# A change to a kernel

A Trainium2 kernel in raw Bass. Each change is traced through the code before it is run; then its result is given, and at the end why.

## The inputs

From the reference program:

~~~python
kernel_name = 'mk_adaln_d2_jaxref_r8_fe24c0'
~~~

The reference program's inputs, by name, type and shape:

~~~text
L0_attn_x: float32 [4, 1024, 128]
L0_attn_W_attn: float32 [128, 384]
L0_attn_b_attn: float32 [384]
L0_attn_W_proj: float32 [128, 128]
L0_attn_b_proj: float32 [128]
L0_ffn_gate_w: float32 [8, 128]
L0_ffn_experts_gate_up: float32 [8, 352, 128]
L0_ffn_experts_down: float32 [8, 128, 176]
L0_ffn_shared_gate_w: float32 [352, 128]
L0_ffn_shared_up_w: float32 [352, 128]
L0_ffn_shared_down_w: float32 [128, 352]
L0_ffn_shared_expert_gate_w: float32 [1, 128]
L0_c: float32 [4, 128]
L0_wmod: float32 [128, 768]
L1_attn_in_W: float32 [128, 128]
L1_attn_in_b: float32 [128]
L1_attn_log_dt: float32 [128]
L1_attn_C: float32 [128, 32, 2]
L1_attn_log_A_real: float32 [128, 32]
L1_attn_A_imag: float32 [128, 32]
L1_attn_D_skip: float32 [128]
L1_attn_glu_W: float32 [256, 128]
L1_attn_glu_b: float32 [256]
L1_attn_out_W: float32 [128, 128]
L1_attn_out_b: float32 [128]
L1_ffn_Wg: float32 [8, 128]
L1_ffn_W1: float32 [8, 352, 128]
L1_ffn_W2: float32 [8, 352, 128]
L1_ffn_W3: float32 [8, 128, 352]
L1_c: float32 [4, 128]
L1_wmod: float32 [128, 768]
~~~

## The kernel

This version passes the check below. Parts that the changes do not touch are left out, as marked.

~~~python
from contextlib import ExitStack
import numpy as np
import concourse.bass as bass
from concourse import mybir
F32 = mybir.dt.float32
BF16 = mybir.dt.bfloat16
U32 = mybir.dt.uint32
ALU = mybir.AluOpType
ACT = mybir.ActivationFunctionType
AX = mybir.AxisListType
P = 128
NB, T, C = 4, 1024, 128
TOK = NB * T
NT = TOK // P
TPB = T // P
ST = 512
NH, HD = 16, 8
HQ = 4
# ... lines 19 to 21 left out
KR = TERMS * HD
# ... lines 23 to 35 left out
def after(eng, sem, n):
    if not (isinstance(n, int) and n <= 0):
        eng.wait_ge(sem, n)
# ... lines 39 to 50 left out
    def __init__(self, eng, sem, base=0):
        self.eng, self.sem, self.base, self.n = eng, sem, base, 0
# ... lines 53 to 60 left out
        ins = v.bn_stats(st[:, u, :], x[:, u, :])
# ... lines 62 to 72 left out
        ins = v.bn_stats(st[:, t, :], w.x[:, t, :])
# ... lines 74 to 83 left out
        sb = lambda n, s, t=F32: ctx.enter_context(nc.sbuf_tensor(n, s, t))
        ps = lambda n, s, t=F32: ctx.enter_context(nc.psum_tensor(n, s, t))
        sem = lambda n: semaphore_of(nc, ctx, n)
# ... lines 87 to 130 left out
            def _(pool):
                pool.memset(w.empty[:], 0.0).then_inc(zero_set, 1)
                pool.memset(spare[:], 0.0).then_inc(zero_set, 1)
                pool.wait_ge(zero_set, 2)
                for k, rows in enumerate((w.empty, spare)):
                    pool.iota(rows[:, :, C:C + 1].bitcast(U32), pattern=[[P, NE], [0, 1]], base=2 * TOK + k * NE * P,
                              channel_multiplier=1).then_inc(zero_set, 1)
            @block.scalar
            def _(act):
                act.wait_ge(c_in, 64)
                nc.scalar.activation(csS[:], csT[:], ACT.Silu).then_inc(silu_done, 1)
                act.wait_ge(st_step, 8)
                nc.scalar.activation(w.t1[:], w.t1[:], ACT.Sqrt).then_inc(root_done, 1)
                s4_exponentials(act)
# ... lines 145 to 193 left out
            def _(pe):
                pe.wait_ge(silu_done, 1)
                for l in range(2):
                    for j in range(6):
                        ins = nc.tensor.matmul(mps[:, l, j, :], wm[:, l, j * C:(j + 1) * C], csS[:, l, :], start=True, stop=True)
                ins.then_inc(cols_ps, 1)
                pe.wait_ge(cols_done, 1)
                for rnd, comps in enumerate(((2, 5), (3, 4), (0, 1))):
                    pe.wait_ge(gate_out, rnd)
                    for l in range(2):
                        for a, j in enumerate(comps):
                            for b in range(NB):
                                ins = nc.tensor.matmul(gps[:, 2 * l + a, b, :], csB[:, l * NB + b, :], wm[:, l, j * C:(j + 1) * C],
                                                       start=True, stop=True)
                    ins.then_inc(gate_ps, 1)
                pe.wait_ge(perm_done, 1)
                for a in range(2):
                    ins = nc.tensor.transpose(pb[:, 2 * a:2 * a + 2], bperm[:, a, :], w.ident[0:2, 0:2])
                ins.then_inc(bias_ps, 1)
                s4_transposes(pe)
def qkv_phase(nc, w, d):
    with ExitStack() as ctx:
        sb = lambda n, s, t=F32: ctx.enter_context(nc.sbuf_tensor(n, s, t))
        ps = lambda n, s, t=F32: ctx.enter_context(nc.psum_tensor(n, s, t))
        sem = lambda n: semaphore_of(nc, ctx, n)
# ... lines 219 to 231 left out
        NS = 2 * NB
        with nc.Block() as block:
# ... lines 234 to 290 left out
            def _(pe):
                def project(b, u):
                    s = 2 * b + u
                    pe.wait_ge(h_done, s + 1)
                    for n in range(4):
                        after(pe, qk_out, 4 * (s - 1) + n + 1)
                        nc.tensor.matmul(pq[:, n, :], w.wqk[:, n, :], hT[u][:], start=True, stop=True).then_inc(qk_ps, 1)
                    after(pe, v_out, s - 1)
                    for j in range(4):
                        ins = nc.tensor.matmul(pv[:, u, j * C:(j + 1) * C], hT[u][:, j * C:(j + 1) * C],
                                               w.wqkv[:, 2 * C:3 * C], start=True, stop=True)
                    ins.then_inc(v_ps, 1)
                def transpose(b, u):
                    s = 2 * b + u
                    pe.wait_ge(norm_done, s + 1)
                    after(pe, h_done, s - 1)
                    for j in range(4):
                        ins = nc.tensor.transpose(pT[:, u, j * C:(j + 1) * C], xn[u][:, j, :], w.ident[:])
                    ins.then_inc(tr_done, 1)
                staged(pe, NS, (1, project), (0, transpose))
            @block.sync
            def _(sp):
                def store(b, u):
                    s = 2 * b + u
                    for n, ready in enumerate((hi_done, mid_done, lo_done)):
                        sp.wait_ge(ready, s + 1)
                        dst = d.qk[:, :, n].rearrange("s b c t -> b c s t")[bass.ds(b, 1), :, :, u * ST:(u + 1) * ST][0]
                        sp.dma_start(dst, term[u][n][:]).then_inc(stored[u], 16)
                for b in range(4):
                    for s in range(2):
                        src = bass.AP(d.onesb.tensor, d.onesb.offset, [[PAIR, 2], [1, PAIR]])
                        sp.dma_start(w.qk[b][64 * s + KR:64 * s + KR + 2, 1].rearrange("p x t -> p (x t)"), src).then_inc(w.ones_in, 16)
                def first_loads(b, u):
                    if b == 1 and u == 0:
                        for half in range(2):
                            sp.wait_ge(stored[half], 16 * 3)
                    if b > 0 and 2 * b + u < 6:
                        load_quad(sp, w, d, 2 * b + u - 2)
                staged(sp, NS, (0, store), (0, first_loads))
                for u in range(2):
                    sp.wait_ge(stored[u], NB * 16 * 3)
# ... lines 332 to 342 left out
OPENING = [0, 3]
# ... lines 344 to 346 left out
PBUF = [0, 1, 2, 3, 0, 1, 2, 0, 1, 3]
# ... lines 348 to 355 left out
NTI = len(TITEMS)
LAST = [max(m for m, units in enumerate(TITEMS) if any(c == cc for cc, u in units)) for c in range(NCH)]
# ... lines 358 to 362 left out
NS = len(SITEMS)
# ... lines 364 to 367 left out
def _ring():
    before = [("s", 0, n) for n in range(NS)] + [("s", 1, 0), ("s", 1, 1), (MAXT, 0, 0), ("s", 1, 2)]
    out = {(t, m): [] for t in range(NQUAD + 1) for m in range(NTI)}
    for t in range(1, NQUAD):
        for n in range(3 if t == 1 else 0, NS):
            at = place_of(t, n)
            out[at // NTI, at % NTI].append(("s", t, n))
        at = place_of(t, NS - 1) + 3
# ... lines 376 to 387 left out
PAIR = 2 * T
def load_quad(sp, w, d, t):
    b, quad, buf = t // NQ, t % NQ, w.qk[t % 4]
    row = 0
    for n, rows in enumerate((3, 2, 1)):
        for side, term, step in ((0, n, 0), (1, 0, C * T)):
            for s in range(2):
                at = b * (3 * C * T) + quad * (HD * HQ * T) + (side * NB * 3 + term) * (C * T) + s * PAIR
                src = bass.AP(d.qk.tensor, at, [[step, rows], [HQ * T, HD], [1, PAIR]])
                lo = 64 * s + row * HD
                sp.dma_start(buf[lo:lo + rows * HD, side].rearrange("p x t -> p (x t)"), src).then_inc(w.qk_in[t % 4], 16)
        row += rows
def attention_phase(nc, w, d):
    with ExitStack() as ctx:
        sb = lambda n, s, t=F32: ctx.enter_context(nc.sbuf_tensor(n, s, t))
        ps = lambda n, s, t=F32: ctx.enter_context(nc.psum_tensor(n, s, t))
        sem = lambda n: semaphore_of(nc, ctx, n)
# ... lines 405 to 438 left out
        with nc.Block() as block:
# ... lines 440 to 473 left out
            def _(sp):
                def max_to_rows(t):
                    sp.wait_ge(s_free, MAX_AT[t])
                    for s in range(2):
                        for r in range(2):
                            at = 64 * s + KR + r
                            sp.dma_start(qk[t % 4][at:at + 1, 0].rearrange("o x (k q) -> o (x k) q", k=TPB),
                                         mrow[t % 2][16 * s:16 * s + 16, r, :]).then_inc(m_in[t % 4], 16)
                max_to_rows(0)
                for t in range(NQUAD):
                    if t + 1 < NQUAD:
                        max_to_rows(t + 1)
                    if t + 4 < NQUAD:
                        sp.wait_ge(t_ready, NTI * (t + 1))
                        load_quad(sp, w, d, t + 4)
            @block.tensor
            def _(pe):
# ... lines 491 to 497 left out
                def s_item(t, n):
# ... lines 499 to 503 left out
                    for at, x in enumerate(heads):
                        for s in range(2):
                            lo = 64 * s
                            ins = nc.tensor.matmul(out[:, s, at * wd:(at + 1) * wd], qk[t % 4][lo:lo + KR, 0, x, i * P:(i + 1) * P],
                                                   qk[t % 4][lo:lo + KR, 1, x, c0:c0 + wd], start=True, stop=not diag,
                                                   skip_group_check=True, tile_position=(lo, 0))
                        for u in range(2 * diag):
                            for s in range(2):
                                lo = 64 * s
                                ins = nc.tensor.matmul(out[:, s, (at + 1) * wd - P + 64 * u:(at + 1) * wd], w.half[lo:lo + 64, 0, u, :],
                                                       w.half[lo:lo + 64, 1, u, 64 * u:], start=False, stop=u == 1,
                                                       skip_group_check=True, tile_position=(lo, 0))
# ... lines 516 to 534 left out
                def scores(t, m):
# ... lines 536 to 539 left out
                    for bank, (c, u) in enumerate(TITEMS[m]):
                        s, x = UNITS[u]
                        lo = 64 * s
                        for j, q0, n, col in CHUNKS[c][1]:
                            ins = nc.tensor.matmul(slot_of(t, m)[:, bank, col:col + n], qk[t % 4][lo:lo + KR + 2, 1, x, j * P:(j + 1) * P],
                                                   qk[t % 4][lo:lo + KR + 2, 0, x, q0:q0 + n], start=True, stop=True,
                                                   skip_group_check=True, tile_position=(lo, 0))
# ... lines 547 to 565 left out
                def after_item(t, m):
                    for c in range(NCH):
                        at = NTI * t + m - LAST[c] - (4 if c in OPENING else 3)
# ... lines 569 to 581 left out
            def _(act):
                def o_copy(t, half):
                    act.wait_ge(pv_done, NCH * t + HALF_END[half] + 1)
                    nc.scalar.copy(osb[half][:], ops[:]).then_inc(o_out, 1)
                for t in range(NQUAD):
                    for m, units in enumerate(TITEMS):
                        c, u = units[0]
                        n = WIDTH[c]
                        for cc, uu in units:
                            if uu == 0:
                                after(act, pv_done, pv_before(t, cc))
                        act.wait_ge(t_ready, NTI * t + m + 1)
                        at = PBUF[c] * HQ + u
                        nc.scalar.activation(prob[:, at:at + len(units), 0:n], slot_of(t, m)[:, :, 0:n], ACT.Exp,
                                             scale=float(HD) ** -0.5).then_inc(exp_done, 1)
                        if m == 3 and t > 0:
                            o_copy(t - 1, 1)
                        if m == 11:
                            o_copy(t, 0)
                o_copy(NQUAD - 1, 1)
            @block.vector
            def _(dve):
# ... lines 604 to 610 left out
                def s_item(t, n):
                    i, c0, wd, heads = SITEMS[n]
                    src = ready()[:, :, 0:len(heads) * wd].rearrange("p s (x k) -> p s x k", k=wd)
# ... lines 614 to 620 left out
                def max_item(t):
                    src = ready()[0:HQ * TPB, 0, 0:P]
                    nc.vector.tensor_copy(mrow[t % 2][:, 0, :], src).then_inc(max_hi, 1)
                    dve.wait_ge(max_hi, t + 1)
                    freed(nc.vector.tensor_tensor(mrow[t % 2][:, 1, :], src, mrow[t % 2][:, 0, :], ALU.subtract))
                def o_item(t, half):
                    src = ready()[:, 0].rearrange("p (x h e) -> p x h e", x=4, h=HQ)
                    nc.vector.reciprocal(rec[half][:], src[:, :, :, HD]).then_inc(rec_done, 1)
                    dve.wait_ge(rec_done, 2 * t + half + 1)
                    dst = w.y[:, t, half * 4:half * 4 + 4, :]
# ... lines 631 to 646 left out
        sb = lambda n, s, t=F32: ctx.enter_context(nc.sbuf_tensor(n, s, t))
        ps = lambda n, s, t=F32: ctx.enter_context(nc.psum_tensor(n, s, t))
        sem = lambda n: semaphore_of(nc, ctx, n)
# ... lines 650 to 657 left out
            def _(act):
                def rows(b, u):
                    after(act, y_tr, 2 * b + u - 1)
                    yb = w.y[:].rearrange("p (b q) k c -> p b k q c", q=NQ)[:, bass.ds(b, 1), u * 4:u * 4 + 4, :, :]
                    for j in range(4):
                        ins = nc.scalar.copy(ys[u][:, j, :].rearrange("p (q c) -> p q c", q=NQ), yb[:, 0, j])
                    ins.then_inc(y_in, 1)
                staged(act, 2 * NB, (0, rows))
            @block.tensor
            def _(pe):
                def transpose(b, u):
                    s = 2 * b + u
                    pe.wait_ge(y_in, s + 1)
                    after(pe, y_T, s - 1)
                    for j in range(4):
                        ins = nc.tensor.transpose(pT[:, u, j * C:(j + 1) * C], ys[u][:, j, :], w.ident[:])
                    ins.then_inc(y_tr, 1)
                def project(b, u):
                    s = 2 * b + u
                    pe.wait_ge(y_T, s + 1)
                    after(pe, x_done, s - 1)
                    for j in range(4):
                        ins = nc.tensor.matmul(po[:, u, j * C:(j + 1) * C], yT[u][:, j * C:(j + 1) * C], w.wo[:], start=True, stop=True)
                    ins.then_inc(o_ps, 1)
                staged(pe, 2 * NB, (0, transpose), (1, project))
            @block.vector
            def _(dve):
                def transposed(b, u):
                    s = 2 * b + u
                    dve.wait_ge(y_tr, s + 1)
                    after(dve, o_ps, s - 1)
                    nc.vector.tensor_copy(yT[u][:], pT[:, u, :]).then_inc(y_T, 1)
                def residual(b, u):
                    s = 2 * b + u
                    dve.wait_ge(o_ps, s + 1)
                    link = Chain(dve, o_step, s)
                    g4 = w.gate[:, 0, bass.ds(b, 1), :].to_broadcast([P, 4, C])
                    link(nc.vector.tensor_tensor(o[u][:], po[:, u, :].rearrange("p (j c) -> p j c", j=4), g4, ALU.mult))
                    xs = w.x[:, bass.ds(b * TPB + u * 4, 4), :]
                    nc.vector.tensor_tensor(xs, xs, o[u][:], ALU.add).then_inc(x_done, 1)
                staged(dve, 2 * NB, (0, transposed), (1, residual))
NE = 8
SI = 352
# ... lines 701 to 703 left out
LAG = 2
RTILES = NT + 1
EMPTY = NE * RTILES
XROWS = (EMPTY + NE) * P
# ... lines 708 to 710 left out
def weights_parts(nc, w, d, layer, ctx, banks_of, freed):
    I = (176, 352)[layer]
# ... lines 713 to 715 left out
    sb = lambda n, s, t=F32: ctx.enter_context(nc.sbuf_tensor(f"{n}_w{layer}", s, t))
    sem = lambda n: semaphore_of(nc, ctx, f"{n}_w{layer}")
# ... lines 718 to 725 left out
    def load(sp, e):
# ... lines 727 to 737 left out
        else:
            for k, src in enumerate(srcs):
                sp.dma_start(rows[u][:, k], src.rearrange("(n p) c -> p n c", p=R)).then_inc(w_in[u], 16)
        sp.dma_start(dn[u][:, 0:dn_src.shape[1]], dn_src).then_inc(w_in[u], 16)
    def transposes(pe, e):
# ... lines 743 to 745 left out
        up, bank = banks_of(e)
# ... lines 747 to 758 left out
    def copies(act, e):
        nk, width = (2, SI) if e == NE else (NK, I)
        act.wait_ge(w_tr, place(e) + 1)
        up, bank = banks_of(e)
# ... lines 763 to 765 left out
        dst, cs = w.shd if e == NE else w.down[:, e], chunks_of(width)
        full = [m for m, cw in enumerate(cs) if cw == cs[0]]
        ins = nc.scalar.copy(dst[0:cs[0], 0:len(full), :], bank[0:cs[0], 0:len(full) * C].rearrange("p (m c) -> p m c", c=C))
# ... lines 769 to 776 left out
def route_parts(nc, w, d, layer, ctx, bank):
    NR = NE + 1 if layer == 0 else NE
    cols = chunks_of(SI)
# ... lines 780 to 783 left out
    sb = lambda n, s, t=F32: ctx.enter_context(nc.sbuf_tensor(f"{n}_{layer}", s, t))
    sem = lambda n: semaphore_of(nc, ctx, f"{n}_{layer}")
# ... lines 786 to 850 left out
    def sync_part(sp):
# ... lines 852 to 859 left out
        for e in range(NE):
            at = sp.value_load(w.tail[0:1, e:e + 1], min_val=0, max_val=XROWS - P)
            sp.dma_start(d.xg[layer][bass.ds(at, P), :], w.empty[:, e]).then_inc(tails_out, 16)
# ... lines 863 to 877 left out
    def vector_part(dve):
        link = Chain(dve, r_step)
# ... lines 880 to 883 left out
        def rows(b):
            dve.wait_ge(root_done, b + 1)
            link(v.reciprocal(w.rstd[:, tiles_of(b)], w.t1[:, tiles_of(b)]))
            for u in range(2):
# ... lines 888 to 894 left out
                v.tensor_tensor(h, h, w.modr[:, 2 * layer, b:b + 1, :].to_broadcast([P, 4, C]), ALU.add).then_inc(h_done, 1)
        def experts_of(b):
# ... lines 897 to 903 left out
            if layer == 0:
                v.tensor_tensor(ex[:, s, :], top[:, s, :], top[:, s, 0:1].to_broadcast([P, TPB, 8]), ALU.subtract).then_inc(sub_done, 1)
# ... lines 906 to 921 left out
        def places(b):
# ... lines 923 to 934 left out
            v.tensor_tensor(row[:], rank_ps.rearrange("p (e t) -> p e t", e=NE),
                            first_row[:].rearrange("p (e o) -> p e o", o=1).to_broadcast([P, NE, TPB]), ALU.add).then_inc(ranked, 1)
# ... lines 937 to 1002 left out
    def scalar_part(act):
# ... lines 1004 to 1006 left out
        def transposed(s):
            act.wait_ge(tr_done, s + 1)
            after(act, lg_ps, s - HB + 1)
            nc.scalar.copy(hT[:, s % HB, :], pT).then_inc(hT_done, 1)
        def second_copy(b):
            act.wait_ge(h_done, 2 * b + 2)
            nc.scalar.copy(w.h[1][:, tiles_of(b), 0:C], w.h[0][:, tiles_of(b), 0:C]).then_inc(h_kept, 1)
# ... lines 1014 to 1059 left out
    def tensor_part(pe):
# ... lines 1061 to 1067 left out
        def logits(s):
# ... lines 1069 to 1071 left out
            for j in range(4):
                at = (4 * u + j) * NR
# ... lines 1074 to 1136 left out
def experts_parts(nc, w, d, layer, ctx, bank, routed):
    cols = chunks_of((176, 352)[layer])
    M = len(cols)
    WST = 3
    sb = lambda n, s, t=F32: ctx.enter_context(nc.sbuf_tensor(f"{n}_{layer}", s, t))
    sem = lambda n: semaphore_of(nc, ctx, f"{n}_{layer}")
# ... lines 1143 to 1161 left out
    def expert_reader(eng):
        words = {}
        def expert(n):
            at = n + LAG
# ... lines 1166 to 1169 left out
    def sync_part(sp):
        sp.wait_ge(routed.tables_set, 2)
        for k in range(2):
            sp.wait_ge(w.scattered[layer][k], 16 * NT)
        rows = d.xg[layer].rearrange("(i p) c -> i p c", p=P)
        for n in range(NSLOT):
            after(sp, y_done, n - UN + 1)
            at = sp.value_load(w.tile_row[0:1, n:n + 1], min_val=0, max_val=EMPTY + NE - 1)
            sp.dma_start(xt[n % UN][:], rows[bass.ds(at, 1)][0]).then_inc(x_in[n % UN], 16)
# ... lines 1179 to 1184 left out
    def scalar_part(act):
        expert = expert_reader(act)
        def x_copy(n):
            act.wait_ge(in_ps, n + 1)
            after(act, up_ps, n - 3)
            nc.scalar.copy(xT[n % 4][:], pT[n % 2]).then_inc(in_T, 1)
        def lay_up(n):
            after(act, up_ps, n - WST + 1)
            e = expert(n)
            nc.scalar.copy(up_at[n % WST][:, M * P:M * P + 352], w.up[:, bass.ds(e, 1)][:, 0, 1, :]).then_inc(up_laid, 1)
# ... lines 1195 to 1217 left out
    def vector_part(dve):
# ... lines 1219 to 1236 left out
        def gated(b):
            of_batch = w.sh[:, b * TPB:(b + 1) * TPB, :]
            nc.vector.tensor_tensor(of_batch, of_batch, w.gate[:, 1, b:b + 1, :].to_broadcast([P, TPB, C]), ALU.mult).then_inc(sh_gated, 1)
# ... lines 1240 to 1304 left out
def combine_parts(nc, w, d, layer, ctx):
    sb = lambda n, s, t=F32: ctx.enter_context(nc.sbuf_tensor(f"{n}_{layer}", s, t))
    sem = lambda n: semaphore_of(nc, ctx, f"{n}_{layer}")
# ... lines 1308 to 1311 left out
    def sync_part(sp):
        for u in range(UN):
            sp.wait_ge(w.y_out[layer][u], 16 * (NSLOT // UN))
        for s in range(2 * NB):
            u = s % 4
            after(sp, x_done, s - 3)
            for k in range(2):
                at = k * TOK + s * ST
                sp.dma_start(gat[k][u], d.yk[at:at + ST, :].rearrange("(j p) c -> p j c", p=P)).then_inc(got[u], 16)
    def vector_part(dve):
        v = nc.vector
        link = Chain(dve, c_step)
# ... lines 1324 to 1351 left out
def layer_phase(nc, w, d, layer):
    with ExitStack() as ctx:
        bank = ctx.enter_context(nc.psum_tensor(f"banks_{layer}", [P, 8, ST], F32))
# ... lines 1355 to 1359 left out
            def _(sp):
                routed.sync(sp)
                experts.sync(sp)
                combined.sync(sp)
            @block.gpsimd
            def _(pool):
                routed.gpsimd(pool)
                experts.gpsimd(pool)
            @block.vector
            def _(dve):
                routed.vector(dve)
                experts.vector(dve)
                combined.vector(dve)
            @block.scalar
            def _(act):
                routed.scalar(act)
                experts.scalar(act)
                combined.scalar(act)
            @block.tensor
            def _(pe):
                routed.tensor(pe)
                experts.tensor(pe)
NSTATE = 32
R_, PH_, CR_, CI_, DR_, DI_ = range(6)
CG = P // NSTATE
NG = C // CG
LW = P + 1
GI = 4
# ... lines 1388 to 1390 left out
    m.u_all = w.v[:].rearrange("p a b c -> p (a b c)").rearrange("p (c t) -> p c t", t=NT)
# ... lines 1392 to 1394 left out
def s4_coefficient_parts(nc, d, m, ctx):
    glub, inb, outb, dskip = m.glub, m.inb, m.outb, m.dskip
    sb = lambda n, s, t=F32: ctx.enter_context(nc.sbuf_tensor(n, s, t))
    ps = lambda n, s, t=F32: ctx.enter_context(nc.psum_tensor(n, s, t))
    sem = lambda n: semaphore_of(nc, ctx, n)
# ... lines 1400 to 1417 left out
    def loads(sp):
        srcs = [d.in_W, d.glu_W[0:C], d.glu_W[C:2 * C], d.out_W]
        for k, src in enumerate(srcs):
            sp.dma_start(wsrc[:, k, :], src).then_inc(s_in, 16)
# ... lines 1422 to 1425 left out
        with nc.allow_non_contiguous_dma(reason="vectors as columns"):
            sp.dma_start(ldt[:], col(d.log_dt)).then_inc(s_in, 16)
            for g in range(GI):
                sp.dma_start(dskip[g * NSTATE:g * NSTATE + CG, :],
                             d.D_skip.rearrange("(n g c) -> g c n", g=GI, c=CG)[g]).then_inc(s_in, 16)
            for k in range(2):
                sp.dma_start(glub[:, k:k + 1], col(d.glu_b[k * C:(k + 1) * C])).then_inc(s_in, 16)
        sp.dma_start(inb[:], d.in_b.rearrange("(o c) -> o c", o=1).to_broadcast([P, C])).then_inc(s_in, 16)
        sp.dma_start(outb[:], d.out_b.rearrange("(o c) -> o c", o=1).to_broadcast([P, C])).then_inc(s_in, 16)
        sp.wait_ge(z_done, 1)
        sp.dma_start(d.coef.rearrange("a (h n) -> h a n", n=NSTATE), co[:]).then_inc(co_out, 16)
# ... lines 1437 to 1456 left out
    def coefficients(dve):
        v = nc.vector
        link = Chain(dve, c_step)
# ... lines 1460 to 1484 left out
        cmul(co[:, CR_, :], co[:, CI_, :], cc[:, :, 0], cc[:, :, 1], zz[:, 1, :], zz[:, 0, :])
        v.tensor_scalar(zz[:, 2, :], ea[:], -1.0, None, ALU.mult)
        link(v.tensor_scalar(zz[:, 3, :], raw[:, 1, :], -1.0, None, ALU.mult))
        cmul(zz[:, 0, :], zz[:, 1, :], co[:, CR_, :], co[:, CI_, :], zz[:, 2, :], zz[:, 3, :])
        link(v.tensor_scalar(den[:], den[:], 2.0, None, ALU.mult))
        v.tensor_tensor(co[:, CR_, :], zz[:, 0, :], den[:], ALU.mult)
        v.tensor_tensor(co[:, CI_, :], zz[:, 1, :], den[:], ALU.mult).then_inc(z_done, 1)
    def results(dve):
# ... lines 1493 to 1498 left out
        v.tensor_copy(m.cols[:], pc[:].rearrange("p (a g) -> p a g", a=6))
    return loads, transposes, exponentials, coefficients, results
def s4_core(nc, w, d, m):
    cols, dskip, inT, inb, u_all, h = m.cols, m.dskip, m.inT, m.inb, m.u_all, m.h_keep
    NI = NG // GI
    CI = GI * CG
    with ExitStack() as ctx:
        sb = lambda n, s, t=F32: ctx.enter_context(nc.sbuf_tensor(n, s, t))
        sem = lambda n: semaphore_of(nc, ctx, n)
        powr = sb("powr", [P, 2, NG, LW])
        arena = sb("arena", [P, 2, NG * LW])
        vr = sb("vr", [P, NI, 2, GI, P])
        cdiag = sb("cdiag", [P, NG, 2, NSTATE])
        s_all, h_all = sb("s_all", [P, TPB, NG, 2, NB]), sb("h_all", [P, TPB, NG, 2, NB])
        q = sb("hq", [P, 2, NG, 2, NB])
        zk = sb("zk", [P, P])
        half_pi, ones = sb("half_pi", [P, 1]), sb("ones_row", [1, P])
        bank = ctx.enter_context(nc.psum_tensor("s4_banks", [P, 8, ST], F32))
        rnd, mag = (arena[:, k].rearrange("p (g l) -> p g l", l=LW) for k in range(2))
        matrix = lambda x, at: x[:, at:at + CI * P].rearrange("p (c l) -> p c l", l=P)
        flat, vflat = arena[:].rearrange("p a x -> p (a x)"), vr[:].rearrange("p n a g l -> p (n a g l)")
        low = [matrix(flat, u * CI * P) for u in range(4)]
# ... lines 1521 to 1538 stand in the diff
        by_l = w.iota[:, 0:LW].rearrange("p (o l) -> p o l", o=1).to_broadcast([P, NG, LW])
        by_g = lambda a: cols[:, a, :].rearrange("p (g o) -> p g o", o=1).to_broadcast([P, NG, LW])
        with nc.Block() as block:
            @block.sync
            def _(sp):
                def matrix_in(n):
                    src = bass.AP(d.kpad.tensor, n * (CI * 2 * P) + 1, [[1, P], [2 * P, CI], [1, P]])
                    sp.dma_start(tz[n], src).then_inc(tz_in[n], 16)
                sp.wait_ge(k_done, 1)
                sp.dma_start(d.kpad[:, 0:P], zk[:]).then_inc(k_stored, 16)
                for g in range(GI):
                    sp.dma_start(d.kpad.rearrange("(n g c) l -> g c n l", g=GI, c=CG)[g, :, :, P:2 * P],
                                 k_all[g * NSTATE:g * NSTATE + CG, :, :]).then_inc(k_stored, 16)
                sp.wait_ge(k_stored, 16 * (1 + GI))
# ... lines 1553 to 1555 left out
                sp.wait_ge(s_ps, NI)
# ... lines 1557 to 1561 left out
                for n in range(NI):
                    sp.wait_ge(y_out, n + 1)
                    dst = bass.AP(d.yt.tensor, n * (CI * TOK), [[P, P], [CG * TOK, GI], [1, P]])
                    sp.dma_start(dst, yl[n % 2]).then_inc(y_st[n % 2], 16)
                for u in range(2):
                    sp.wait_ge(y_st[u], 16 * (NI // 2))
            @block.vector
            def _(dve):
                v = nc.vector
                link = Chain(dve, i_step)
                def rows(s):
                    b, t0 = s // 2, 4 * s
                    for t in range(t0, t0 + 4):
                        ins = v.tensor_scalar(h[:, t, :], w.x[:, t, :], w.mean[:, t:t + 1], w.rstd[:, t:t + 1], ALU.subtract, ALU.mult)
                    link(ins)
                    hs = h[:, t0:t0 + 4, :]
                    link(v.tensor_tensor(hs, hs, w.moda[:, 1, b:b + 1, :].to_broadcast([P, 4, C]), ALU.mult))
# ... lines 1579 to 1591 stand in the diff
                step(v.tensor_tensor(powr[:, 1], by_l, by_g(PH_), ALU.mult))
                step(v.tensor_scalar(rnd, powr[:, 1], ROUND, ROUND, ALU.add, ALU.subtract))
                v.tensor_tensor(powr[:, 1], powr[:, 1], rnd, ALU.subtract).then_inc(phase_done, 1)
                step(v.memset(cdiag[:], 0.0))
                for c in range(CG):
                    r = slice(c * NSTATE, (c + 1) * NSTATE)
                    v.tensor_copy(cdiag[r, :, 0, c], cols[r, CR_, :])
                    ins = v.tensor_scalar(cdiag[r, :, 1, c], cols[r, CI_, :], -1.0, None, ALU.mult)
                ins.then_inc(diag_done, 1)
                for s in range(3):
                    rows(s)
                dve.wait_ge(size_done, 1)
                for a in range(2):
                    dve.wait_ge(sin_done, a + 1)
                    v.tensor_tensor(powr[:, 1 - a], powr[:, 1 - a], mag, ALU.mult).then_inc(powers_done, 1)
                for s in range(3, 2 * NB):
                    rows(s)
                dve.wait_ge(k_out, NI)
                for g in range(GI):
                    r = slice(g * NSTATE, g * NSTATE + CG)
                    v.tensor_tensor(k_all[r, :, 0], k_all[r, :, 0], dskip[r, :], ALU.add)
                v.memset(zk[:], 0.0).then_inc(k_done, 1)
                for n in range(NI):
                    states_out(n)
                dve.wait_ge(s_out, NI)
                link = Chain(dve, r_step)
                dve.wait_ge(k_stored, 16 * (1 + GI))
                link(v.memset(h_all[:, 0], 0.0))
                for t in range(1, TPB):
                    hp = h_all[:, t - 1].rearrange("p g a b -> p g (a b)")
                    for k, a in enumerate((DR_, DI_)):
                        cb = cols[:, a, :].rearrange("p (g o) -> p g o", o=1).to_broadcast([P, NG, 2 * NB])
                        ins = v.tensor_tensor(q[:, k].rearrange("p g a b -> p g (a b)"), hp, cb, ALU.mult)
                    link(ins)
# ... lines 1626 to 1642 stand in the diff
                    hb = h[:, b * TPB:(b + 1) * TPB, :]
# ... lines 1644 to 1655 stand in the diff
                    act.wait_ge(tr_done, s + 1)
                    after(act, u_ps, s - 1)
                    nc.scalar.copy(hT[s % 2], bank[:, s % 2, :]).then_inc(hT_done, 1)
                def inputs_out(s):
                    act.wait_ge(u_ps, s + 1)
                    dst = u_all.rearrange("p c t -> p t c")[:, 4 * s:4 * s + 4, :]
                    nc.scalar.copy(dst, bank[:, 2 + s % 2, :].rearrange("p (j c) -> p j c", j=4)).then_inc(u_out, 1)
                def powers_out(n):
                    act.wait_ge(v_ps, n + 1)
                    for a in range(2):
                        ins = nc.scalar.copy(vr[:, n, a], bank[:, 4 + a, :].rearrange("p (g l) -> p g l", g=GI))
                    ins.then_inc(v_out, 1)
# ... lines 1668 to 1679 stand in the diff
                    nc.scalar.activation(yl[n % 2], bank[:, (4 + n) % 8, :].rearrange("p (g l) -> p g l", g=GI), ACT.Gelu).then_inc(y_out, 1)
                for g in range(NG):
                    ins = nc.scalar.activation(mag[:, g, :], w.iota[:, 0:LW], ACT.Exp, scale=cols[:, R_, g:g + 1])
                ins.then_inc(size_done, 1)
                act.wait_ge(phase_done, 1)
                nc.scalar.activation(powr[:, 0], powr[:, 1], ACT.Abs).then_inc(phase_done, 1)
                act.wait_ge(phase_done, 2)
                nc.scalar.activation(powr[:, 1], powr[:, 1], ACT.Sin, scale=TWO_PI).then_inc(sin_done, 1)
                nc.scalar.activation(powr[:, 0], powr[:, 0], ACT.Sin, scale=-TWO_PI, bias=half_pi[:]).then_inc(sin_done, 1)
                transposed(0)
# ... lines 1690 to 1693 left out
                inputs_out(2)
                powers_out(0)
                for i in range(3):
                    powers_out(2 * i + 1)
                    transposed(3 + i)
                    powers_out(2 * i + 2)
                    inputs_out(3 + i)
                powers_out(7)
                for i in range(2):
                    transposed(6 + i)
# ... lines 1704 to 1717 stand in the diff
                    pe.wait_ge(h_done, s + 1)
                    after(pe, hT_done, s - 1)
                    for j in range(4):
                        ins = nc.tensor.matmul(bank[:, s % 2, j * C:(j + 1) * C], h[:, 4 * s + j, :], w.flip[:], start=True, stop=True)
                    ins.then_inc(tr_done, 1)
                def project(s):
                    pe.wait_ge(hT_done, s + 1)
                    after(pe, u_out, s - 1)
                    out = bank[:, 2 + s % 2, :]
                    nc.tensor.matmul(out, ones[:], inb[0:1, :].rearrange("p (o c) -> p o c", o=1).to_broadcast([1, 4, C]), start=True, stop=False,
                                     skip_group_check=True)
                    for j in range(4):
                        ins = nc.tensor.matmul(out[:, j * C:(j + 1) * C], hT[s % 2][:, j * C:(j + 1) * C], inT[:], start=False, stop=True,
                                               skip_group_check=True)
                    ins.then_inc(u_ps, 1)
                def powers(n):
                    pe.wait_ge(powers_done, 2)
                    after(pe, v_out, n)
                    for a in range(2):
                        for g in range(GI):
                            ins = nc.tensor.transpose(bank[:, 4 + a, g * P:(g + 1) * P], powr[:, a, n * GI + g, 0:P], w.ident[:])
                    ins.then_inc(v_ps, 1)
                def kernel(n):
                    pe.wait_ge(diag_done, 1)
                    after(pe, k_out, n - 1)
                    for a in range(2):
                        for g in range(GI):
                            ins = nc.tensor.matmul(bank[g * NSTATE:(g + 1) * NSTATE, 6 + n % 2, 0:P], cdiag[:, n * GI + g, a, :],
                                                   powr[:, a, n * GI + g, 0:P], start=a == 0, stop=a == 1, skip_group_check=True,
                                                   tile_position=(0, g * NSTATE))
# ... lines 1748 to 1759 stand in the diff
                    for g in range(GI):
                        for c in range(CG):
                            ins = nc.tensor.matmul(bank[c * NT:(c + 1) * NT, (4 + n) % 8, g * P:(g + 1) * P], u_all[:, n * CI + g * CG + c, :],
                                                   tz[n][:, g * CG + c, :], start=g == 0, stop=False, skip_group_check=True,
# ... lines 1764 to 1774 stand in the diff
                project(0)
                transpose(2)
                project(1)
                project(2)
                powers(0)
                for i in range(3):
                    powers(2 * i + 1)
                    transpose(3 + i)
                    powers(2 * i + 2)
                    project(3 + i)
# ... lines 1785 to 1791 left out
                for n in range(NI):
                    states(n)
                pe.wait_ge(k_out, NI)
                for n in range(4):
                    local_part(n)
                pe.wait_ge(s_out, NI)
                for n in range(4, NI):
# ... lines 1799 to 1804 left out
        sb = lambda n, s, t=F32: ctx.enter_context(nc.sbuf_tensor(n, s, t))
        ps = lambda n, s, t=F32: ctx.enter_context(nc.psum_tensor(n, s, t))
        sem = lambda n: semaphore_of(nc, ctx, n)
# ... lines 1808 to 1817 left out
            def _(sp):
                def load(b, u):
                    s = 2 * b + u
                    after(sp, z_ps, s - 1)
                    sp.dma_start(yT[u][:], d.yt[:, bass.ds(s * ST, ST)]).then_inc(y_in[u], 16)
                staged(sp, 2 * NB, (0, load))
            @block.tensor
            def _(pe):
                def gates(b, u):
                    s = 2 * b + u
                    pe.wait_ge(y_in[u], 16 * b + 16)
                    after(pe, y2_done, s - 1)
                    for k in range(2):
                        ins = nc.tensor.matmul(pz[:, 2 * u + k, :], gluT[:, k, :], yT[u][:], start=True, stop=True)
                    ins.then_inc(z_ps, 1)
                def project(b, u):
                    s = 2 * b + u
                    pe.wait_ge(y2_done, s + 1)
                    after(pe, o_step, s)
                    for j in range(4):
                        ins = nc.tensor.matmul(po[:, u, j * C:(j + 1) * C], y2[u][:, j * C:(j + 1) * C], outT[:], start=True, stop=True)
                    ins.then_inc(o_ps, 1)
                staged(pe, 2 * NB, (0, gates), (1, project))
            @block.scalar
            def _(act):
                def sigmoid(b, u):
                    s = 2 * b + u
                    act.wait_ge(z_ps, s + 1)
                    after(act, y2_done, s - 1)
                    nc.scalar.activation(sig[u][:], pz[:, 2 * u + 1, :], ACT.Sigmoid, bias=glub[:, 1:2]).then_inc(sg_done, 1)
                staged(act, 2 * NB, (0, sigmoid))
            @block.vector
            def _(dve):
                v = nc.vector
                def gated(b, u):
                    s = 2 * b + u
                    dve.wait_ge(sg_done, s + 1)
                    after(dve, o_ps, s - 1)
                    v.scalar_tensor_tensor(out=y2[u][:], in0=pz[:, 2 * u, :], scalar=glub[:, 0:1], in1=sig[u][:],
                                           op0=ALU.add, op1=ALU.mult).then_inc(y2_done, 1)
                def residual(b, u):
                    s = 2 * b + u
                    dve.wait_ge(o_ps, s + 1)
                    link = Chain(dve, o_step, s)
                    link(v.tensor_tensor(o[u][:], po[:, u, :].rearrange("p (j c) -> p j c", j=4),
                                         w.gate[:, 2, bass.ds(b, 1), :].to_broadcast([P, 4, C]), ALU.mult))
                    xs = w.x[:, bass.ds(b * TPB + u * 4, 4), :]
                    v.tensor_tensor(xs, xs, o[u][:], ALU.add).then_inc(x_done, 1)
                staged(dve, 2 * NB, (0, gated), (1, residual))
def program(nc, d):
    d.qk = nc.dram_tensor("qk", [2, NB, 3, C, T], BF16, kind="Internal").ap()
# ... lines 1869 to 1871 left out
    d.yt = nc.dram_tensor("yt", [C, TOK], F32, kind="Internal").ap()
    d.kpad = nc.dram_tensor("kpad", [C, 2 * P], F32, kind="Internal").ap()
    w = Work()
    with ExitStack() as ctx:
        sb = lambda n, shape, t=F32: ctx.enter_context(nc.sbuf_tensor(n, shape, t))
# ... lines 1877 to 1898 left out
        m.cols = sb("cols", [P, 6, NG])
        operands = ExitStack()
        w.qk = [operands.enter_context(nc.sbuf_tensor(f"qk{b}", [P, 2, 2, T], BF16)) for b in range(4)]
# ... lines 1902 to 1939 left out
def _constants():
    bf16 = mybir.dt.np(BF16)
    at = np.arange(P)
# ... lines 1943 to 1973 left out
~~~

## The check

Each version is built for the chip and then run in the instruction-level simulator with its race detector on. The run must end, and the outputs must be finite and agree with the reference within bounds. A version can fail by a data race, a semaphore race, a deadlock, NaN or inf, wrong values, a read of memory that it has not written, or a refusal by the build. The simulator fills memory that was never written with NaN and refuses most reads of bytes that still belong to an earlier tile.

## Change 1, to the kernel above

~~~diff
--- before.py
+++ after.py
@@ -1521,18 +1521,17 @@
         tz = low + [matrix(vflat, (2 + u) * CI * P) for u in range(2)] + low[0:2]
         qc = vflat[:, 0:4 * NG * NT].rearrange("p (k g t) -> p k g t", k=4, g=NG)
         h_c = cdiag
-        hflat, sflat = h_all[:].rearrange("p t g a b -> p (t g a b)"), s_all[:].rearrange("p t g a b -> p (t g a b)")
+        hflat = h_all[:].rearrange("p t g a b -> p (t g a b)")
         hT = [hflat[:, u * ST:(u + 1) * ST] for u in range(2)]
         k_all = hflat[:, 2 * ST:4 * ST].rearrange("p (n l) -> p n l", l=P)
         yl = [hflat[:, u * ST:(u + 1) * ST].rearrange("p (g l) -> p g l", g=GI) for u in range(2)]
-        hd = [sflat[:, u * 2 * ST:(u + 1) * 2 * ST].rearrange("p (g a c t) -> p g a c t", g=GI, a=2, c=CG) for u in range(2)]
         p_step, i_step, r_step, o_step = sem("p_step"), sem("i_step"), sem("r_step4"), sem("o_step4")
         phase_done, size_done, sin_done, powers_done, diag_done = (sem("phase_done"), sem("size_done"), sem("ssin_done"),
                                                                   sem("powers_done"), sem("diag_done"))
         h_done, tr_done, hT_done, u_ps, u_out = (sem("sh_done"), sem("str_done"), sem("shT_done"), sem("u_ps"), sem("u_out"))
         v_ps, v_out, k_ps, k_out, k_done, k_stored = (sem("v_ps4"), sem("v_out4"), sem("k_ps"), sem("k_out"), sem("k_done"),
                                                      sem("k_stored"))
-        scanned, s_ps, s_out, hc_done, z_set, hd_done = sem("scanned"), sem("s_ps4"), sem("s_out4"), sem("hc_done"), sem("z_set"), sem("hd_done")
+        s_ps, s_out, hc_done = sem("s_ps4"), sem("s_out4"), sem("hc_done")
         tz_in = [sem(f"tz_in{n}") for n in range(NI)]
         t_ps, y_ps, y_out = sem("t_ps"), sem("y_ps"), sem("y_out4")
         y_st = [sem(f"y_st{u}") for u in range(2)]
@@ -1579,13 +1578,9 @@
                     v.tensor_tensor(hs, hs, w.moda[:, 0, b:b + 1, :].to_broadcast([P, 4, C]), ALU.add).then_inc(h_done, 1)
                 def states_out(n):
                     dve.wait_ge(s_ps, n + 1)
-                    for c in range(CG):
-                        r = slice(c * NSTATE, (c + 1) * NSTATE)
-                        src = bank[r, 2 * (n % 2):2 * (n % 2) + 2, :].rearrange("p a (g c b t) -> p a g c b t", g=GI, c=CG, b=NB)
-                        for a in range(2):
-                            dst = s_all[r, :, n * GI:(n + 1) * GI, a, :].rearrange("p t g b -> p g b t")
-                            ins = v.tensor_copy(dst, src[:, a, :, c])
-                    ins.then_inc(s_out, 1)
+                    src = bank[:, n % 4, 0:2 * GI * NT].rearrange("p (x t) -> p x t", t=TPB)
+                    dst = s_all[:, :, n * GI:(n + 1) * GI].rearrange("p t g a b -> p (g a b) t")
+                    v.tensor_copy(dst, src).then_inc(s_out, 1)
                 step = Chain(dve, p_step)
                 v.memset(ones[:], 1.0)
                 v.memset(half_pi[:], np.pi / 2)
@@ -1626,17 +1621,19 @@
                     link(v.tensor_tensor(q[:, 0], q[:, 0], s_all[:, t - 1], ALU.add))
                     v.tensor_tensor(h_all[:, t, :, 0, :], q[:, 0, :, 0, :], q[:, 1, :, 1, :], ALU.subtract)
                     link(v.tensor_tensor(h_all[:, t, :, 1, :], q[:, 0, :, 1, :], q[:, 1, :, 0, :], ALU.add))
-                dve.sem_inc(scanned, 1)
-                hr, hi = (h_all[:, :, :, a, :].rearrange("p t g b -> p g b t") for a in range(2))
-                cb = lambda a: cols[:, a, :].rearrange("p (g o u) -> p g o u", o=1, u=1).to_broadcast([P, NG, NB, TPB])
-                by_tile = lambda x: x.rearrange("p g (b t) -> p g b t", b=NB)
-                v.tensor_tensor(by_tile(qc[:, 0]), hr, cb(CR_), ALU.mult)
-                v.tensor_tensor(by_tile(qc[:, 1]), hi, cb(CI_), ALU.mult)
-                v.tensor_tensor(by_tile(qc[:, 2]), hr, cb(CI_), ALU.mult)
-                link(v.tensor_tensor(by_tile(qc[:, 3]), hi, cb(CR_), ALU.mult))
-                v.tensor_tensor(h_c[:, :, 0, :], qc[:, 0], qc[:, 1], ALU.subtract)
-                v.scalar_tensor_tensor(out=h_c[:, :, 1, :], in0=qc[:, 2], scalar=-1.0, in1=qc[:, 3], op0=ALU.mult,
-                                       op1=ALU.subtract).then_inc(hc_done, 1)
+                PIECE = NG // 4
+                for k in range(4):
+                    gs = slice(k * PIECE, (k + 1) * PIECE)
+                    hr, hi = (h_all[:, :, gs, a, :].rearrange("p t g b -> p g b t") for a in range(2))
+                    cb = lambda a: cols[:, a, gs].rearrange("p (g o u) -> p g o u", o=1, u=1).to_broadcast([P, PIECE, NB, TPB])
+                    by_tile = lambda x: x.rearrange("p g (b t) -> p g b t", b=NB)
+                    v.tensor_tensor(by_tile(qc[:, 0, gs]), hr, cb(CR_), ALU.mult)
+                    v.tensor_tensor(by_tile(qc[:, 1, gs]), hi, cb(CI_), ALU.mult)
+                    v.tensor_tensor(by_tile(qc[:, 2, gs]), hr, cb(CI_), ALU.mult)
+                    link(v.tensor_tensor(by_tile(qc[:, 3, gs]), hi, cb(CR_), ALU.mult))
+                    v.tensor_tensor(h_c[:, gs, 0, :], qc[:, 0, gs], qc[:, 1, gs], ALU.subtract)
+                    v.scalar_tensor_tensor(out=h_c[:, gs, 1, :], in0=qc[:, 2, gs], scalar=-1.0, in1=qc[:, 3, gs], op0=ALU.mult,
+                                           op1=ALU.subtract).then_inc(hc_done, 1)
                 link = Chain(dve, o_step)
                 link(v.tensor_tensor(h[:], h[:], m.outb[:].rearrange("p (o c) -> p o c", o=1).to_broadcast([P, NT, C]), ALU.add))
                 for b in range(NB):
@@ -1644,12 +1641,6 @@
                     ins = v.tensor_tensor(hb, hb, w.gate[:, 2, b:b + 1, :].to_broadcast([P, TPB, C]), ALU.mult)
                 link(ins)
                 v.tensor_tensor(w.x[:], w.x[:], h[:], ALU.add)
-            @block.gpsimd
-            def _(pool):
-                pool.wait_ge(scanned, 1)
-                for u in range(2):
-                    ins = pool.memset(hd[u], 0.0)
-                ins.then_inc(z_set, 1)
             @block.scalar
             def _(act):
                 def transposed(s):
@@ -1668,12 +1659,6 @@
                 def kernel_out(n):
                     act.wait_ge(k_ps, n + 1)
                     nc.scalar.copy(k_all[:, n, :], bank[:, 6 + n % 2, 0:P]).then_inc(k_out, 1)
-                def states_in(n):
-                    after(act, y_ps, n - 1)
-                    for c in range(CG):
-                        r = slice(c * NSTATE, (c + 1) * NSTATE)
-                        ins = nc.scalar.copy(hd[n % 2][r, :, :, c, :], h_c[r, n * GI:(n + 1) * GI, :, :])
-                    ins.then_inc(hd_done, 1)
                 def gelu(n):
                     act.wait_ge(y_ps, n + 1)
                     after(act, y_st[n % 2], 16 * (n // 2))
@@ -1704,14 +1689,8 @@
                     for n in range(4 * i, 4 * i + 4):
                         kernel_out(n)
                     inputs_out(6 + i)
-                act.wait_ge(z_set, 1)
-                act.wait_ge(hc_done, 1)
-                states_in(0)
-                states_in(1)
                 for n in range(NI):
                     gelu(n)
-                    if n + 2 < NI:
-                        states_in(n + 2)
             @block.tensor
             def _(pe):
                 def transpose(s):
@@ -1748,12 +1727,14 @@
                     ins.then_inc(k_ps, 1)
                 def states(n):
                     pe.wait_ge(v_out, n + 1)
-                    after(pe, s_out, n - 1)
-                    for a in range(2):
-                        for g in range(GI):
-                            ins = nc.tensor.matmul(bank[:, 2 * (n % 2) + a, g * P:(g + 1) * P], vr[:, n, a, g, :],
-                                                   u_all[:, (n * GI + g) * CG:(n * GI + g + 1) * CG, :].rearrange("p c t -> p (c t)"),
-                                                   start=True, stop=True)
+                    after(pe, s_out, n - 3)
+                    for g in range(GI):
+                        for a in range(2):
+                            at = (2 * g + a) * NT
+                            for c in range(CG):
+                                r = slice(c * NSTATE, (c + 1) * NSTATE)
+                                ins = nc.tensor.matmul(bank[r, n % 4, at:at + NT], vr[:, n, a, g, r], u_all[:, (n * GI + g) * CG + c, :],
+                                                       start=True, stop=True, skip_group_check=True, tile_position=(0, c * NSTATE))
                     ins.then_inc(s_ps, 1)
                 def local_part(n):
                     pe.wait_ge(tz_in[n], 16)
@@ -1764,11 +1745,14 @@
                                                    tile_position=(0, c * NT))
                     ins.then_inc(t_ps, 1)
                 def state_part(n):
-                    pe.wait_ge(hd_done, n + 1)
+                    pe.wait_ge(hc_done, n // 2 + 1)
                     for g in range(GI):
                         for a in range(2):
-                            ins = nc.tensor.matmul(bank[:, (4 + n) % 8, g * P:(g + 1) * P], hd[n % 2][:, g, a].rearrange("p c t -> p (c t)"),
-                                                   powr[:, a, n * GI + g, 1:LW], start=False, stop=a == 1, skip_group_check=True)
+                            for c in range(CG):
+                                r = slice(c * NSTATE, (c + 1) * NSTATE)
+                                ins = nc.tensor.matmul(bank[r, (4 + n) % 8, g * P:(g + 1) * P], h_c[r, n * GI + g, a, :],
+                                                       powr[r, a, n * GI + g, 1:LW], start=False, stop=a == 1, skip_group_check=True,
+                                                       tile_position=(c * NSTATE, c * NSTATE))
                     ins.then_inc(y_ps, 1)
                 transpose(0)
                 transpose(1)
~~~

### Trace

1. The hunks, in order.
   - Setup: `sflat` and `hd` (views of `s_all`) go; semaphores `scanned`, `z_set`, `hd_done` go.
   - `states_out`: one copy from `bank[:, n % 4, 0:2*GI*NT]` to `s_all`, replacing eight copies.
   - Vector tail: `h_c` is computed in four pieces of `NG // 4` groups; `hc_done` rises four times.
   - The gpsimd block that zeroed `hd` goes.
   - Scalar: `states_in` and its waits on `z_set` and `hc_done` go.
   - PE `states`: 32-column tiles into bank `n % 4`, with `after(pe, s_out, n - 3)`.
   - PE `state_part`: 32x32 diagonal tiles read `h_c` directly; wait `hc_done >= n // 2 + 1`.

2. Constants. P=128, NSTATE=32, CG=4, C=128, so NG=32, GI=4, NI=8, CI=16; NT=32, TPB=8, NB=4. PIECE=8 groups. `cdiag` is [128, 32, 2, 32], so `h_c[r, g, a, :]` is 32 x 32, with 32 = NT columns. That fits.

3. `states` shapes. lhsT `vr[:, n, a, g, r]` is [128, 32], rhs `u_all[:, channel, :]` is [128, 32], and the output is `bank[r, n%4, at:at+32]`, 32 partitions. `at` runs to (2*3+1)*32 = 224, ending at 256 = 2*GI*NT. Old form: the full 128x128 product of all states against all (c, t), of which only the diagonal c blocks were copied. New block c: columns r of `vr` (channel c's states) against channel c. Same values. K is 128 with tile_position (0, c*32), so row tile 0 and the column from the output partition, as the Trainium skill's tensor engine page requires. The kernel's `kernel(n)` has the same form with K=128.

4. Start flags in `states`. Each matmul has start=True and is a single-shot group, so clearing the bank × quadrant bits does not hurt data already written. All column tiles share row tile 0, so no two row tiles meet in a bank.

5. `states_out` order. src columns are ((g*2+a)*4+b)*8+t, since t index of NT is b*TPB+t. `(x t)` with t=8 gives x = (g, a, b). dst `s_all[:, :, n*4:(n+1)*4]` is [P, 8, 4, 2, 4] rearranged to p (g a b) t. Grouping g a b in memory: strides g=8, a=4, b=1, so they merge; t stride is 256. Shapes [128, 32, 8] on both sides. Same as the old mapping `p t g b` per a and c. Good.

6. Bank reuse in `states`. n writes bank n%4; `after(s_out, n-3)` means n=4 waits s_out>=1, n=7 waits 4. Copy n-4 is done when s_out >= n-3. Correct.
   Do banks 0–3 have earlier users? Banks 0,1 held transposes (`transposed` on Scalar) and banks 2,3 `project` outputs, read by `inputs_out`. Old `states(0)` wrote banks 0,1 and `states(1)` banks 2,3. New: states(0) bank 0, (1) bank 1, (2) bank 2, (3) bank 3. Was anything ordering the old `states(1)` against `inputs_out(7)` on bank 3? The lines just before `states` are left out (1785–1791). The PE must wait for u_out for all of u_all, since states read `u_all` for all tiles. states(0) reads u_all, written by all eight `inputs_out`, so a wait for u_out >= 8 must stand there already; that also covers banks 2 and 3. hT_done 8 precedes u_ps 8, covering banks 0 and 1. Closed, as far as the needed wait for u_all goes.

7. Bank use afterwards. `local_part(n)` writes bank (4+n)%8: n=0..3 banks 4–7, after `k_out` NI; n=4..7 banks 0–3, after `pe.wait_ge(s_out, NI)`. Banks 0–3 are all read by then. Banks 4,5 were read by `powers_out(7)`, whose v_out 8 is waited for by states(7).

8. `state_part` against `local_part`. local writes `bank[c*NT:(c+1)*NT, ...]` with start at g==0, stop False: each quadrant c, columns g*128. lhsT there has K=128 (tz, full rows), tile (0, c*32). At g=0 the bits clear for the bank × quadrant; g=1..3 overwrite clear bits. Then state_part with start=False accumulates. Partitions r = c*32, rows: lhsT `h_c[r, group, a, :]` K=32, M=32; rhs `powr[r, a, group, 1:129]` 32x128. Output rows are t of channel c. Old form: block-diagonal `hd` of column c*32+t with rows r. Equivalent. Tile position (c*32, c*32) agrees with the start partitions.

9. Different row tiles into one bank: do they collide? The PSUM page says two TensorE writes from different row tiles of one tiling mode into one bank × quadrant raise an error. Here row tile c writes quadrant c only, so different quadrants; within a quadrant always row tile c. But `local_part` of the same bank used K=128 (row tile 0 spanning all rows) into quadrant c; does state_part n follow it closely? A 128-row matmul occupies all row groups, so it shares rows with every following 32-row tile. The tensor page says matmuls start and complete in program order. The old `s_item` code already mixes row tiles at (lo,0) into `out[:, s, ...]`, separate banks. For the neighbour pair, the last local matmul is into quadrant 3 and the first state matmul writes quadrant 0. Between, fifteen or more other matmuls of local_part of later n usually stand. Tiles of one quadrant are four matmuls apart. The AWS quotation that different row tiles cannot write the same bank at once is broader; the measured statement speaks only of one bank × quadrant. This is a modest suspicion, not settled by an unseen simulator rule.

10. `hc_done` gating. state_part(n) reads groups 4n..4n+3. Piece k has groups 8k..8k+7, i.e. n=2k,2k+1. Wait n//2+1: n=0,1 need 1; n=7 needs 4. The h_c second half carries the increment; the first half (`h_c[:, gs, 0]`) is issued earlier on Vector without a semaphore. The old code had the same pair under one `hc_done`, and strict FIFO completion covers the preceding write; ScalarE and VectorE queues are strict FIFO. Inside piece k, `link` follows the four products only at the last, the earlier three riding on it. The pieces use distinct `qc[:, k, gs]` columns, so no reuse.

11. First read in the pieces: the previous `link` on `h_all` at t=7 precedes; the a=0 write at t=7 is followed by the linked one. Chain waits at the link call (its body is left out, but the scan relies on waiting after each increment). `h_all` reads are then fine. `qc` lies over `vr` bytes: vflat 0:4*32*32 = 4096, read by PE `states`, which finished at s_ps 8 before s_out 8. The `tz` entries 4 and 5 at vflat 6*2048 = 12288 offset? matrix(vflat, (2+u)*2048) covers 4096..8191; no overlap with qc.

12. `h_c = cdiag`: PE reads of `cdiag` in `kernel` ended before `k_out` NI, which Vector waited for. Good.

13. Removed things. `s_all` was reused by `hd`; now it is not, so fewer hazards. The Scalar loop is now only `gelu(n)`: act waits y_ps n+1 and y_st. yl overlaps `hflat[0:1024]`, i.e. `h_all` t=0..3! `h_all` per t is 32*2*4 = 256 floats; yl[0] = 0:512 (t 0,1), yl[1] = 512:1024 (t 2,3). Vector reads `h_all` for all t in every piece k. gelu(0) runs after y_ps >= 1, which needs hc_done >= 1 only. So gelu(0) writes yl[0] over h_all t=0,1 while Vector pieces 1–3 still read `hr`, `hi` with `p t g b` over t=0..7, groups 8..31.

14. Can anything else order it? gelu waits y_ps n+1 and `y_st`; the removed `act.wait_ge(hc_done, 1)` used to mean the whole of h_c. y_ps 1 follows state_part(0) with hc_done >= 1. So unless the PE order between makes state_part(0) later: the left-out lines 1799 on hold the order of local_part and state_part. state_part(0) waits only for hc_done 1; an earlier state_part of higher n is implausible, as gelu takes y_ps in order. gelu(0) writes 512 floats including groups 8..31 at t=0 and t=1; pieces 1, 2, 3 read those columns. A race with nothing ordering it; values may also come out wrong, but the detector would report the conflict first.

15. Weighing. Shapes, tiles, banks and flags hold; row tile mixing is a lesser doubt. The firm fault is the early release of `gelu` over `h_all` while later pieces still read it. The forecast is a data race in SBUF between Scalar's `yl` write and Vector's `h_all` reads.

Verdict before the run: it fails with a data race (chance of passing: 5 in 100).

### Result

The version failed with a data race.

~~~text
RaceCondition: Single-core race (core 0)
WRITE(h_all) without proper synchronization with prior op READ(h_all) which is DVE instruction #1453, but this WRITE is only synchronized with DVE instructions through #1450.
Prior Instruction I-15698 : DVE TensorTensor out=[dt.float32@vr_set+2304:[[8192, 128], [1, 256]]] in=[dt.float32@h_all_set+64:[[2048, 128], [8, 8], [1, 4], [256, 8]], dt.float32@cols_set+104:[[192, 128], [1, 8], [0, 4], [0, 8]]] op=AluOpType.mult 
Current Instruction I-15843 : ACT Activation wait:S[y_ps]>=1 out=[dt.float32@h_all_set:[[2048, 128], [1, 512]]] in=[dt.float32@s4_banks_set+2048:[[4096, 128], [1, 512]], 0, 1, 0] func=ActivationFunctionType.Gelu  update:S[y_out4]++1
~~~

## Trying a fix

Step 13 found it. DVE #1453 is piece 1's third product: `vr_set+2304` is `qc[:, 2, 8:16]`, `h_all_set+64` group 8. `gelu(0)`, behind `y_ps` 1, is ordered only through #1450, piece 0. Scalar must await all four `hc_done` increments; `yl[1]` needs the same.

~~~diff
--- before.py
+++ after.py
@@ -1690,4 +1690,5 @@
                         kernel_out(n)
                     inputs_out(6 + i)
+                act.wait_ge(hc_done, 4)
                 for n in range(NI):
                     gelu(n)
~~~

Each `hc_done` increment follows its piece's four products, so count 4 covers every Vector read of `h_all` before either `yl` buffer is written. Vector's pieces wait for nothing that `gelu` produces, so no cycle arises, and `state_part` keeps its early start. The remaining risk is a fault hidden behind this one: the diagonal row tiles of `state_part` in one PSUM bank, or the left-out PE order. Both look sound, and a pass is likely. Chance of passing: 88 in 100.

The patched version passed the check.

The race detector reported no conflict once Scalar waits for `hc_done` 4; the patched version was not run on a chip. The wait cures the fault: `yl[0]` and `yl[1]` hold all groups of steps 0 to 3, so every piece must have read `h_all`. It gives up any overlap of `gelu` with pieces 1 to 3. Giving `yl` bytes outside `h_all` would be another place to mend.

## Why change 1 failed

The rule is that a buffer laid over another may be written only after the last read of the bytes below it, and here every piece reads steps 0 to 3 of `h_all`. Before the change one `hc_done` followed all of `h_c`, and Scalar's `act.wait_ge(hc_done, 1)` preceded the first `gelu`. A chip could be harmed: the Trainium skill's architecture page calls unsynchronized access by independent engines a real hazard, so later pieces could read Gelu output as state.

The trace in hindsight. The forecast was right, and steps 13 and 14 decided it.

Step 8 is false in "lhsT there has K=128 (tz, full rows)": lhsT is `u_all[:, n * CI + g * CG + c, :]`, and `tz[n]` is the moving operand; K=128 holds.

Step 6's wait on `u_out`, step 9's "fifteen or more other matmuls" and its "separate banks", step 11's body of `Chain`, and step 14's PE order rested on left-out lines. The row tiles that step 9 doubts stand unchanged in the patched version, and the simulator accepted them there.

To carry over. When one completion signal is split into pieces, list every buffer that the early signal lets a downstream engine write, aliases included, and check whether the later pieces still read or write those bytes. For each buffer that the signal lets an engine read, check whether a later piece still writes the bytes read.
